# Two 1250-row tables moved from gather to one-hot lookup, with the engine schedules of the tower reordered to match

A Trainium2 kernel in raw Bass, reviewed for correctness before it was run.

## The reference

~~~python
import numpy as np
import jax
import jax.numpy as jnp
def _softmax(x, axis=-1):
    return jax.nn.softmax(x, axis=axis)
def _gelu(x):
    return jax.nn.gelu(x, approximate=True)
def _silu(x):
    return jax.nn.silu(x)
def _sigmoid(x):
    return jax.nn.sigmoid(x)
def _layernorm(x, axis=-1, eps=1e-05):
    m = jnp.mean(x, axis=axis, keepdims=True)
    v = jnp.var(x, axis=axis, keepdims=True)
    return (x - m) / jnp.sqrt(v + eps)
def _scatter_add(tgt, idx, src, axis=0):
    return tgt.at[idx].add(src)
def _segment_sum(src, seg, n):
    return jax.ops.segment_sum(src, seg, n)
kernel_name = 'mk_dlrm_tower_d1_rec_r8_e07e4a'
def setup_inputs(seed: int=0):
    np.random.seed(seed)
    _w = jnp.asarray
    def _rec_inputs():
        import jax
        import jax.numpy as jnp
        _tk = jax.random.key(seed)
        dense_ctx = jax.random.normal(jax.random.fold_in(_tk, 190), (512, 16), jnp.float32)
        ids = jnp.stack([jax.random.randint(jax.random.fold_in(_tk, 200 + f), (512,), 0, v, jnp.int32) for f, v in enumerate([1250, 12500, 1250, 1250, 1000, 1000, 1000, 12500, 12500, 125000, 1000, 1250, 12500, 12500, 1000, 1250, 12500, 1250, 1000, 1250, 12500, 12500, 1000, 1000, 1000, 1250, 1250])], axis=1)
        tbl_0 = 0.05 * jax.random.normal(jax.random.fold_in(_tk, 500 + 0), (1250, 128), jnp.float32)
        tbl_1 = 0.05 * jax.random.normal(jax.random.fold_in(_tk, 500 + 1), (12500, 128), jnp.float32)
        tbl_2 = 0.05 * jax.random.normal(jax.random.fold_in(_tk, 500 + 2), (1250, 128), jnp.float32)
        tbl_3 = 0.05 * jax.random.normal(jax.random.fold_in(_tk, 500 + 3), (1250, 128), jnp.float32)
        tbl_4 = 0.05 * jax.random.normal(jax.random.fold_in(_tk, 500 + 4), (1000, 128), jnp.float32)
        tbl_5 = 0.05 * jax.random.normal(jax.random.fold_in(_tk, 500 + 5), (1000, 128), jnp.float32)
        tbl_6 = 0.05 * jax.random.normal(jax.random.fold_in(_tk, 500 + 6), (1000, 128), jnp.float32)
        tbl_7 = 0.05 * jax.random.normal(jax.random.fold_in(_tk, 500 + 7), (12500, 128), jnp.float32)
        tbl_8 = 0.05 * jax.random.normal(jax.random.fold_in(_tk, 500 + 8), (12500, 128), jnp.float32)
        tbl_9 = 0.05 * jax.random.normal(jax.random.fold_in(_tk, 500 + 9), (125000, 128), jnp.float32)
        tbl_10 = 0.05 * jax.random.normal(jax.random.fold_in(_tk, 500 + 10), (1000, 128), jnp.float32)
        tbl_11 = 0.05 * jax.random.normal(jax.random.fold_in(_tk, 500 + 11), (1250, 128), jnp.float32)
        tbl_12 = 0.05 * jax.random.normal(jax.random.fold_in(_tk, 500 + 12), (12500, 128), jnp.float32)
        tbl_13 = 0.05 * jax.random.normal(jax.random.fold_in(_tk, 500 + 13), (12500, 128), jnp.float32)
        tbl_14 = 0.05 * jax.random.normal(jax.random.fold_in(_tk, 500 + 14), (1000, 128), jnp.float32)
        tbl_15 = 0.05 * jax.random.normal(jax.random.fold_in(_tk, 500 + 15), (1250, 128), jnp.float32)
        tbl_16 = 0.05 * jax.random.normal(jax.random.fold_in(_tk, 500 + 16), (12500, 128), jnp.float32)
        tbl_17 = 0.05 * jax.random.normal(jax.random.fold_in(_tk, 500 + 17), (1250, 128), jnp.float32)
        tbl_18 = 0.05 * jax.random.normal(jax.random.fold_in(_tk, 500 + 18), (1000, 128), jnp.float32)
        tbl_19 = 0.05 * jax.random.normal(jax.random.fold_in(_tk, 500 + 19), (1250, 128), jnp.float32)
        tbl_20 = 0.05 * jax.random.normal(jax.random.fold_in(_tk, 500 + 20), (12500, 128), jnp.float32)
        tbl_21 = 0.05 * jax.random.normal(jax.random.fold_in(_tk, 500 + 21), (12500, 128), jnp.float32)
        tbl_22 = 0.05 * jax.random.normal(jax.random.fold_in(_tk, 500 + 22), (1000, 128), jnp.float32)
        tbl_23 = 0.05 * jax.random.normal(jax.random.fold_in(_tk, 500 + 23), (1000, 128), jnp.float32)
        tbl_24 = 0.05 * jax.random.normal(jax.random.fold_in(_tk, 500 + 24), (1000, 128), jnp.float32)
        tbl_25 = 0.05 * jax.random.normal(jax.random.fold_in(_tk, 500 + 25), (1250, 128), jnp.float32)
        tbl_26 = 0.05 * jax.random.normal(jax.random.fold_in(_tk, 500 + 26), (1250, 128), jnp.float32)
        _rk = jax.random.fold_in(_tk, 7)
        W_top1 = 0.0521996 * jax.random.normal(jax.random.fold_in(_tk, 801), (367, 512), jnp.float32)
        W_top2 = 0.0441942 * jax.random.normal(jax.random.fold_in(_tk, 802), (512, 256), jnp.float32)
        W_top3 = 0.0625 * jax.random.normal(jax.random.fold_in(_tk, 803), (256, 1), jnp.float32)
        b_top1 = jnp.zeros((512,), jnp.float32)
        b_top2 = jnp.zeros((256,), jnp.float32)
        return (dense_ctx, ids, tbl_0, tbl_1, tbl_2, tbl_3, tbl_4, tbl_5, tbl_6, tbl_7, tbl_8, tbl_9, tbl_10, tbl_11, tbl_12, tbl_13, tbl_14, tbl_15, tbl_16, tbl_17, tbl_18, tbl_19, tbl_20, tbl_21, tbl_22, tbl_23, tbl_24, tbl_25, tbl_26, W_top1, b_top1, W_top2, b_top2, W_top3)
    dense_ctx, ids, tbl_0, tbl_1, tbl_2, tbl_3, tbl_4, tbl_5, tbl_6, tbl_7, tbl_8, tbl_9, tbl_10, tbl_11, tbl_12, tbl_13, tbl_14, tbl_15, tbl_16, tbl_17, tbl_18, tbl_19, tbl_20, tbl_21, tbl_22, tbl_23, tbl_24, tbl_25, tbl_26, W_top1, b_top1, W_top2, b_top2, W_top3 = _rec_inputs()
    def _L0_rec_setup():
        import jax, jax.numpy as jnp
        import numpy as np
        key = jax.random.key(seed)
        B, F, D = (2048, 27, 128)
        inputs = jax.random.normal(key, (B, F, D), dtype=jnp.float32)
        return {'inputs': inputs, 'num_feas': F}
    _L0_rec_all = _L0_rec_setup()
    _L0_rec_in = {k: v for k, v in _L0_rec_all.items() if k in ()}
    del _L0_rec_all
    return {'dense_ctx': dense_ctx, 'ids': ids, 'tbl_0': tbl_0, 'tbl_1': tbl_1, 'tbl_2': tbl_2, 'tbl_3': tbl_3, 'tbl_4': tbl_4, 'tbl_5': tbl_5, 'tbl_6': tbl_6, 'tbl_7': tbl_7, 'tbl_8': tbl_8, 'tbl_9': tbl_9, 'tbl_10': tbl_10, 'tbl_11': tbl_11, 'tbl_12': tbl_12, 'tbl_13': tbl_13, 'tbl_14': tbl_14, 'tbl_15': tbl_15, 'tbl_16': tbl_16, 'tbl_17': tbl_17, 'tbl_18': tbl_18, 'tbl_19': tbl_19, 'tbl_20': tbl_20, 'tbl_21': tbl_21, 'tbl_22': tbl_22, 'tbl_23': tbl_23, 'tbl_24': tbl_24, 'tbl_25': tbl_25, 'tbl_26': tbl_26, 'W_top1': W_top1, 'b_top1': b_top1, 'W_top2': W_top2, 'b_top2': b_top2, 'W_top3': W_top3}
def reference(dense_ctx, ids, tbl_0, tbl_1, tbl_2, tbl_3, tbl_4, tbl_5, tbl_6, tbl_7, tbl_8, tbl_9, tbl_10, tbl_11, tbl_12, tbl_13, tbl_14, tbl_15, tbl_16, tbl_17, tbl_18, tbl_19, tbl_20, tbl_21, tbl_22, tbl_23, tbl_24, tbl_25, tbl_26, W_top1, b_top1, W_top2, b_top2, W_top3):
    import jax
    import jax.numpy as jnp
    def _L0_rec_ref(inputs, num_feas):
        import jax, jax.numpy as jnp
        import numpy as np
        dot_products = jnp.einsum('bnd,bmd->bnm', inputs, inputs)
        r, c = np.tril_indices(num_feas, k=-1)
        flat_interactions = dot_products[:, c, r]
        return flat_interactions
    e = jnp.stack([tbl_0[ids[:, 0]], tbl_1[ids[:, 1]], tbl_2[ids[:, 2]], tbl_3[ids[:, 3]], tbl_4[ids[:, 4]], tbl_5[ids[:, 5]], tbl_6[ids[:, 6]], tbl_7[ids[:, 7]], tbl_8[ids[:, 8]], tbl_9[ids[:, 9]], tbl_10[ids[:, 10]], tbl_11[ids[:, 11]], tbl_12[ids[:, 12]], tbl_13[ids[:, 13]], tbl_14[ids[:, 14]], tbl_15[ids[:, 15]], tbl_16[ids[:, 16]], tbl_17[ids[:, 17]], tbl_18[ids[:, 18]], tbl_19[ids[:, 19]], tbl_20[ids[:, 20]], tbl_21[ids[:, 21]], tbl_22[ids[:, 22]], tbl_23[ids[:, 23]], tbl_24[ids[:, 24]], tbl_25[ids[:, 25]], tbl_26[ids[:, 26]]], axis=1)
    z = _L0_rec_ref(e, 27)
    z = z.reshape(z.shape[0], -1)
    h = jnp.concatenate([z, dense_ctx], axis=1)
    h = jnp.maximum(h @ W_top1 + b_top1, 0.0)
    h = jnp.maximum(h @ W_top2 + b_top2, 0.0)
    y = h @ W_top3
    return y
_drawn_inputs = setup_inputs
def setup_inputs(seed=0):
    import zlib
    import numpy as np
    out = dict(_drawn_inputs(seed))
    spreads = {'b_top1': (0.0, 0.1), 'b_top2': (0.0, 0.1)}
    factors = {}
    for name, (base, spread) in spreads.items():
        noise = np.random.default_rng([zlib.crc32(name.encode()), seed]).standard_normal(out[name].shape)
        drawn = base * np.exp(spread * noise) if base else spread * noise
        out[name] = jnp.asarray(drawn.astype(out[name].dtype))
    for name, factor in factors.items():
        out[name] = (out[name] * factor).astype(out[name].dtype)
    return out
~~~

## The kernel before

This version passed the check below.

~~~python
import numpy as np
import concourse.bass as bass
from concourse import mybir
from contextlib import ExitStack
B = 512
F = 27
D = 128
ND = 16
H1, H2 = 512, 256
P = 128
T = B // P
SLOT = 32
GS = P // SLOT
GROUPS = P // GS
UNIT = 8
GB = 3
HS = 2
HM = HS * SLOT
HN = HS * F
UNITS = GROUPS // UNIT
BANK = 512
HALF = (F - 1) // 2
MERGED = HALF + 1
TURNED = HALF * SLOT
ROWS = HALF * F + HALF
KC = 3
KL = ROWS - (KC - 1) * P
assert 0 < KL and KL + ND <= P
ROWS_OH = 1000
CH = 8
CR = ROWS_OH // CH
CA = CR // 16 * 16
ACT_C = CH - 1
ONEHOT = [4, 5, 6, 10, 14, 18, 22, 23, 24]
X = len(ONEHOT)
NT = 4
GATHERED = [f for f in range(F) if f not in ONEHOT]
NG = len(GATHERED)
ORDER = ONEHOT + GATHERED
TRANS = 4
TG = [(a, min(a + TRANS, NG)) for a in range(0, NG, TRANS)]
NTG = len(TG)
EB = 3
MC = H1 // P
MC2 = H2 // P
WARM = 11
TURN_BUSY = 2
BETWEEN = [0, 1, 1, 1, 1, 1, 1, 1, 1]
EARLY_TR = sum(BETWEEN)
assert len(BETWEEN) == X
def fill_order():
    groups = [("tr", t, g) for t in range(T) for g in range(NTG)]
    order = []
    for n in range(X):
        order.append(("oh", n))
        order += groups[:BETWEEN[n]]
        groups = groups[BETWEEN[n]:]
    return order + groups
def tower(nc, ids, ids_t, dense_t, tbls, w1, w2, cols, pick, y):
    fp32, f32r, i32 = mybir.dt.float32, mybir.dt.float32r, mybir.dt.int32
    ALU = mybir.AluOpType
    ACT = mybir.ActivationFunctionType
    FILLS = fill_order()
    FILL_NO = {w: i for i, w in enumerate(FILLS)}
    EARLY = FILLS[:X + EARLY_TR]
    def bank(i):
        return i % 4 if i < len(EARLY) else i % 2
    def before(i):
        return next((j for j in range(i - 1, -1, -1) if bank(j) == bank(i)), None)
    def taker(i):
        return "act" if i < len(EARLY) or i % 2 else "dve"
    def taken_of(i):
        return sum(taker(j) == taker(i) for j in range(i + 1))
    with ExitStack() as ctx:
        def sb(name, shape, dt=fp32):
            return ctx.enter_context(nc.sbuf_tensor(name, shape, dt))
        def pb(name, shape):
            return ctx.enter_context(nc.psum_tensor(name, shape, fp32))
        def sem(name):
            return ctx.enter_context(nc.semaphore(name))
        ids_sb = sb("ids_sb", [P, T, F], i32)
        ids_bc = sb("ids_bc", [P, NT, B], i32)
        table = sb("table", [CR, NT, CH * D])
        high = sb("high", [CR, 2, CH * D], f32r)
        low = sb("low", [CR, 2, CH * D], f32r)
        onehot = sb("onehot", [CR, 2, CH, B], f32r)
        row_int = sb("row_int", [P, CH], i32)
        row_no = sb("row_no", [P, CH])
        emb = sb("emb", [P, EB, NG, D])
        embT = sb("embT", [P, T, P, SLOT])
        ident = sb("ident", [P, P])
        prod = sb("prod", [P, 2, GROUPS, MERGED])
        pairs = sb("pairs", [P, 2, TURNED])
        pairsT = sb("pairsT", [P, T, KC, P])
        pick_sb = sb("pick_sb", [P, 3, MERGED], i32)
        w1_sb = sb("w1_sb", [P, KC, H1])
        w2_sb = sb("w2_sb", [P, MC, H2])
        cols_sb = sb("cols_sb", [P, MC + 2 * MC2])
        b1_sb = cols_sb[:, 0:MC]
        b2_sb = cols_sb[:, MC:MC + MC2]
        w3_sb = cols_sb[:, MC + MC2:MC + 2 * MC2]
        h1 = sb("h1", [P, MC, P])
        h2 = sb("h2", [P, MC2, P])
        y_sb = sb("y_sb", [1, B])
        fill = pb("fill", [P, 4, BANK])
        gram = [pb(f"gram{i}", [P, BANK]) for i in range(GB)]
        gram = [g[:, 0:UNIT * HN].rearrange("p (g j) -> p g j", j=HN) for g in gram]
        layer = [fill[:, 2 + i, :] for i in range(2)]
        sums3 = pb("sums3", [1, P])[:]
        ids_in = sem("ids_in")
        idsbc_in = [sem(f"idsbc_in{n}") for n in range(X)]
        table_in = [sem(f"table_in{n}") for n in range(X)]
        w_in = sem("w_in")
        gathered = [[sem(f"gathered{t}_{g}") for g in range(NTG)] for t in range(T)]
        row_made = sem("row_made")
        row_ready = sem("row_ready")
        ident_zero = sem("ident_zero")
        ident_ready = sem("ident_ready")
        zeros_ready = sem("zeros_ready")
        onehot_v = sem("onehot_v")
        distance_ready = sem("distance_ready")
        onehot_a = sem("onehot_a")
        high_ready = sem("high_ready")
        low_ready = sem("low_ready")
        filled = sem("filled")
        taken_v = sem("taken_v")
        taken_a = sem("taken_a")
        gram_ready = sem("gram_ready")
        prod_a = sem("prod_a")
        merged = sem("merged")
        columns_ready = sem("columns_ready")
        pairs_ready = sem("pairs_ready")
        turned = sem("turned")
        pairsT_a = sem("pairsT_a")
        pairsT_v = sem("pairsT_v")
        layer1_ready = sem("layer1_ready")
        h1_a = sem("h1_a")
        h1_v = sem("h1_v")
        layer2_ready = sem("layer2_ready")
        h2_a = sem("h2_a")
        h2_v = sem("h2_v")
        layer3_ready = sem("layer3_ready")
        y_ready = sem("y_ready")
        y_out = sem("y_out")
        block = ctx.enter_context(nc.Block())
        @block.sync
        def _(sp):
            def load_onehot(n):
                f = ONEHOT[n]
                if n >= NT:
                    sp.wait_ge(filled, FILL_NO[("oh", n - NT)] + 1)
                sp.dma_start(ids_bc[:, n % NT, :], ids_t[f:f + 1, :].broadcast_to([P, B])).then_inc(idsbc_in[n], 16)
                rows = tbls[f].rearrange("(p c) d -> p (c d)", c=CH)
                sp.dma_start(table[0:CA, n % NT, :], rows[0:CA]).then_inc(table_in[n], 16)
                sp.dma_start(table[CA:CR, n % NT, :], rows[CA:CR]).then_inc(table_in[n], 16)
            sp.dma_start(ids_sb[:], ids.rearrange("(t p) f -> p t f", p=P)).then_inc(ids_in, 16)
            for n in range(NT):
                load_onehot(n)
            sp.dma_start(w1_sb[:], w1).then_inc(w_in, 16)
            sp.dma_start(w2_sb[:], w2.rearrange("(c p) n -> p c n", p=P)).then_inc(w_in, 16)
            sp.dma_start(cols_sb[:], cols).then_inc(w_in, 16)
            sp.dma_start(pick_sb[:], pick).then_inc(w_in, 16)
            sp.dma_start(pairsT[KL:KL + ND, :, KC - 1, :], dense_t.rearrange("n (t b) -> n t b", t=T)).then_inc(w_in, 16)
            for n in range(NT, X):
                load_onehot(n)
            sp.wait_ge(y_ready, T)
            sp.dma_start(y, y_sb[:, :]).then_inc(y_out, 16)
            sp.wait_ge(y_out, 16)
        @block.gpsimd
        def _(pool):
            nc.gpsimd.iota(row_int[:], pattern=[[1, CH]], base=0, channel_multiplier=CH).then_inc(row_made, 1)
            nc.gpsimd.memset(ident[:], 0.0).then_inc(ident_zero, 1)
            pool.wait_ge(ident_zero, 1)
            nc.gpsimd.affine_select(out=ident[:], in_=ident[:], compare_op=ALU.not_equal, fill=1.0, base=0,
                                    pattern=[[-1, P]], channel_multiplier=1).then_inc(ident_ready, 1)
            pool.wait_ge(ids_in, 16)
            for t in range(T):
                for g, (a, e) in enumerate(TG):
                    if t >= EB:
                        pool.wait_ge(filled, FILL_NO[("tr", t - EB, g)] + 1)
                    for n in range(a, e):
                        f = GATHERED[n]
                        nc.gpsimd.indirect_dma_start(
                            out=emb[:, t % EB, n, :], out_offset=None, in_=tbls[f],
                            in_offset=bass.IndirectOffsetOnAxis(ap=ids_sb[:, t, f:f + 1], axis=0),
                        ).then_inc(gathered[t][g], 16)
        def take_fill(eng, copy, taken, what):
            i = FILL_NO[what]
            eng.wait_ge(filled, i + 1)
            if what[0] == "oh":
                copy(embT[:, :, :, what[1]].rearrange("p t b -> p (t b)"), fill[:, bank(i), :]).then_inc(taken, 1)
            else:
                _, t, g = what
                a, e = TG[g]
                copy(embT[:, t, :, X + a:X + e],
                     fill[:, bank(i), 0:(e - a) * P].rearrange("p (n b) -> p b n", b=P)).then_inc(taken, 1)
        @block.vector
        def _(dve):
            def make_onehot(n):
                if n >= 2:
                    dve.wait_ge(filled, FILL_NO[("oh", n - 2)] + 1)
                dve.wait_ge(idsbc_in[n], 16)
                for c in range(ACT_C):
                    nc.vector.tensor_scalar(onehot[:, n % 2, c, :], ids_bc[0:CR, n % NT, :], row_no[0:CR, c:c + 1],
                                            None, ALU.is_equal).then_inc(onehot_v, 1)
                dve.wait_ge(high_ready, 2 * n + 2)
                nc.vector.tensor_tensor(low[:, n % 2, :], table[:, n % NT, :], high[:, n % 2, :].bitcast(fp32),
                                        ALU.subtract).then_inc(low_ready, 1)
            def take_transposes(*groups):
                for t, g in groups:
                    if taker(FILL_NO[("tr", t, g)]) == "dve":
                        take_fill(dve, nc.vector.tensor_copy, taken_v, ("tr", t, g))
            def take_products(t, u):
                i = t * UNITS + u
                dve.wait_ge(prod_a, i + 1)
                for k, col in enumerate((HALF, F, F + HALF)):
                    if k > 0:
                        dve.wait_ge(merged, 3 * i + k)
                    nc.vector.copy_predicated(prod[:, t % 2, u * UNIT:(u + 1) * UNIT, :],
                                              pick_sb[:, k, :].unsqueeze(1).broadcast_to([P, UNIT, MERGED]),
                                              gram[i % GB][:, :, col:col + MERGED]).then_inc(merged, 1)
            def turn(t):
                dve.wait_ge(merged, 3 * UNITS * (t + 1))
                if t >= 2:
                    dve.wait_ge(turned, t - 1)
                by_column = prod[:, t % 2, :, :].rearrange("p g c -> p c g")
                nc.vector.transpose(pairs[:, t % 2, :].rearrange("p (i c) -> p c i", c=HALF),
                                    by_column[:, 0:HALF, :]).then_inc(columns_ready, 1)
                dve.wait_ge(columns_ready, t + 1)
                nc.vector.transpose(pairs[:, t % 2, HALF * F:HALF * F + SLOT],
                                    by_column[:, HALF, :]).then_inc(pairs_ready, 1)
            def take_turned(t):
                dve.wait_ge(turned, t + 1)
                nc.vector.tensor_copy(pairsT[0:KL, t, KC - 1, :], layer[1][0:KL, 0:P]).then_inc(pairsT_v, 1)
            def take_layer1(t):
                dve.wait_ge(layer1_ready, 2 * t + 2)
                if t > 0:
                    dve.wait_ge(layer2_ready, 2 * t)
                for m in (2, 3):
                    nc.vector.tensor_scalar(h1[:, m, :], layer[1][:, (m - 2) * P:(m - 1) * P], b1_sb[:, m:m + 1],
                                            0.0, ALU.add, ALU.max).then_inc(h1_v, 1)
            def take_layer2(t):
                dve.wait_ge(layer2_ready, 2 * t + 2)
                if t > 0:
                    dve.wait_ge(layer3_ready, t)
                nc.vector.tensor_scalar(h2[:, 1, :], layer[1][:, 0:P], b2_sb[:, 1:2], 0.0, ALU.add,
                                        ALU.max).then_inc(h2_v, 1)
            def take_layer3(t):
                dve.wait_ge(layer3_ready, t + 1)
                nc.vector.tensor_copy(y_sb[:, t * P:(t + 1) * P].rearrange("o (g s) -> o s g", s=GS),
                                      sums3.rearrange("o (s g) -> o s g", s=GS)).then_inc(y_ready, 1)
            nc.vector.memset(embT[:, :, :, F:SLOT].rearrange("p t b s -> p (t b) s"), 0.0).then_inc(zeros_ready, 1)
            dve.wait_ge(row_made, 1)
            nc.vector.tensor_copy(row_no[:], row_int[:]).then_inc(row_ready, 1)
            dve.wait_ge(row_ready, 1)
            for n in range(X):
                make_onehot(n)
            dve.wait_ge(w_in, 80)
            dve.wait_ge(zeros_ready, 1)
            for u in range(UNITS):
                take_products(0, u)
            turn(0)
            take_transposes((1, 3), (1, 4))
            take_turned(0)
            for u in range(UNITS):
                take_products(1, u)
            turn(1)
            take_layer1(0)
            take_transposes((2, 0))
            take_layer2(0)
            take_turned(1)
            take_transposes((2, 1))
            take_layer3(0)
            take_layer1(1)
            take_transposes((2, 2))
            take_layer2(1)
            take_transposes((2, 3))
            take_layer3(1)
            take_transposes((2, 4))
            for u in range(UNITS):
                take_products(2, u)
            turn(2)
            take_transposes((3, 0), (3, 1))
            take_turned(2)
            take_transposes((3, 2))
            take_layer1(2)
            take_transposes((3, 3))
            take_layer2(2)
            take_layer3(2)
            take_transposes((3, 4))
            for u in range(UNITS):
                take_products(3, u)
            turn(3)
            take_turned(3)
            take_layer1(3)
            take_layer2(3)
            take_layer3(3)
        @block.scalar
        def _(act):
            def take_transposes(*groups):
                for t, g in groups:
                    if taker(FILL_NO[("tr", t, g)]) == "act":
                        take_fill(act, nc.scalar.copy, taken_a, ("tr", t, g))
            def take_products(t, u):
                i = t * UNITS + u
                act.wait_ge(gram_ready, i + 1)
                if t >= 2 and u == 0:
                    act.wait_ge(pairs_ready, t - 1)
                nc.scalar.copy(prod[:, t % 2, u * UNIT:(u + 1) * UNIT, :],
                               gram[i % GB][:, :, 0:MERGED]).then_inc(prod_a, 1)
            def take_turned(t):
                act.wait_ge(turned, t + 1)
                nc.scalar.copy(pairsT[:, t, 0:2, :],
                               layer[0][:, 0:2 * P].rearrange("p (k b) -> p k b", k=2)).then_inc(pairsT_a, 1)
            def take_layer1(t):
                act.wait_ge(layer1_ready, 2 * t + 1)
                if t > 0:
                    act.wait_ge(layer2_ready, 2 * t)
                for m in (0, 1):
                    nc.scalar.activation(h1[:, m, :], layer[0][:, m * P:(m + 1) * P], ACT.Relu,
                                         bias=b1_sb[:, m:m + 1]).then_inc(h1_a, 1)
            def take_layer2(t):
                act.wait_ge(layer2_ready, 2 * t + 1)
                if t > 0:
                    act.wait_ge(layer3_ready, t)
                nc.scalar.activation(h2[:, 0, :], layer[0][:, 0:P], ACT.Relu, bias=b2_sb[:, 0:1]).then_inc(h2_a, 1)
            def onehot_chunk(n):
                if n >= 2:
                    act.wait_ge(filled, FILL_NO[("oh", n - 2)] + 1)
                act.wait_ge(idsbc_in[n], 16)
                chunk = onehot[:, n % 2, ACT_C, :]
                nc.scalar.activation(chunk, ids_bc[0:CR, n % NT, :], ACT.Abs, bias=row_no[0:CR, ACT_C:ACT_C + 1],
                                     scale=-1.0).then_inc(distance_ready, 1)
                act.wait_ge(distance_ready, n + 1)
                nc.scalar.activation(chunk, chunk.bitcast(fp32), ACT.Relu, bias=1.0, scale=-1.0).then_inc(onehot_a, 1)
            def round_table(n):
                act.wait_ge(table_in[n], 32)
                if n >= 2:
                    act.wait_ge(filled, FILL_NO[("oh", n - 2)] + 1)
                half = CH * D // 2
                for a in (0, half):
                    nc.scalar.copy(high[:, n % 2, a:a + half], table[:, n % NT, a:a + half]).then_inc(high_ready, 1)
            act.wait_ge(row_ready, 1)
            onehot_chunk(0)
            round_table(0)
            onehot_chunk(1)
            round_table(1)
            act.wait_ge(zeros_ready, 1)
            for what in EARLY:
                take_fill(act, nc.scalar.copy, taken_a, what)
                if what[0] == "oh" and what[1] + 2 < X:
                    round_table(what[1] + 2)
                    onehot_chunk(what[1] + 2)
            act.wait_ge(w_in, 80)
            act.wait_ge(zeros_ready, 1)
            for u in range(UNITS):
                take_products(0, u)
            take_transposes((1, 3), (1, 4))
            take_turned(0)
            for u in range(UNITS):
                take_products(1, u)
            take_layer1(0)
            take_transposes((2, 0))
            take_layer2(0)
            take_turned(1)
            take_transposes((2, 1))
            take_layer1(1)
            take_transposes((2, 2))
            take_layer2(1)
            take_transposes((2, 3), (2, 4))
            for u in range(UNITS):
                take_products(2, u)
            take_transposes((3, 0), (3, 1))
            take_turned(2)
            take_transposes((3, 2))
            take_layer1(2)
            take_transposes((3, 3))
            take_layer2(2)
            take_transposes((3, 4))
            for u in range(UNITS):
                take_products(3, u)
            take_turned(3)
            take_layer1(3)
            take_layer2(3)
        @block.tensor
        def _(pe):
            def bank_free(i):
                j = before(i)
                if j is not None:
                    pe.wait_ge(taken_v if taker(j) == "dve" else taken_a, taken_of(j))
            def one_hot(n):
                i = FILL_NO[("oh", n)]
                bank_free(i)
                for c in range(CH):
                    if c % (CH // 2) == 0:
                        pe.wait_ge(high_ready, 2 * n + 1 + c // (CH // 2))
                    if c == ACT_C:
                        pe.wait_ge(onehot_a, n + 1)
                    else:
                        pe.wait_ge(onehot_v, n * ACT_C + c + 1)
                    nc.tensor.matmul(fill[:, bank(i), :], high[:, n % 2, c * D:(c + 1) * D], onehot[:, n % 2, c, :],
                                     start=(c == 0), stop=False)
                pe.wait_ge(low_ready, n + 1)
                for c in range(CH):
                    last = nc.tensor.matmul(fill[:, bank(i), :], low[:, n % 2, c * D:(c + 1) * D],
                                            onehot[:, n % 2, c, :], start=False, stop=(c == CH - 1))
                last.then_inc(filled, 1)
            def transposes(t, g):
                i = FILL_NO[("tr", t, g)]
                bank_free(i)
                a, e = TG[g]
                pe.wait_ge(gathered[t][g], 16 * (e - a))
                for n in range(a, e):
                    last = nc.tensor.transpose(fill[:, bank(i), (n - a) * P:(n - a + 1) * P], emb[:, t % EB, n, :],
                                               ident[:])
                last.then_inc(filled, 1)
            def products(t, u):
                i = t * UNITS + u
                if u == 0:
                    last_fill = max(FILL_NO[("tr", t, NTG - 1)], FILL_NO[("oh", X - 1)])
                    for j in (last_fill - 1, last_fill):
                        pe.wait_ge(taken_v if taker(j) == "dve" else taken_a, taken_of(j))
                if i >= GB:
                    pe.wait_ge(merged, 3 * (i - GB + 1))
                for g in range(UNIT):
                    for h in range(GS // HS):
                        b = (u * UNIT + g) * GS + HS * h
                        pair = embT[:, t, b:b + HS, :]
                        last = nc.tensor.matmul(gram[i % GB][HM * h:HM * (h + 1), g, :],
                                                pair.rearrange("p b s -> p (b s)"), pair[:, :, 0:F],
                                                start=True, stop=True)
                last.then_inc(gram_ready, 1)
            def turn(t):
                pe.wait_ge(pairs_ready, t + 1)
                if t == 0:
                    pe.wait_ge(taken_a, len(EARLY))
                else:
                    pe.wait_ge(h2_a, t)
                    pe.wait_ge(h2_v, t)
                for k in range(KC):
                    rows = KL if k == KC - 1 else P
                    last = nc.tensor.transpose(layer[k // 2][0:rows, k % 2 * P:(k % 2 + 1) * P],
                                               pairs[:, t % 2, k * P:k * P + rows], ident[:])
                last.then_inc(turned, 1)
            def layer1(t, ms):
                pe.wait_ge(pairsT_a, t + 1)
                pe.wait_ge(pairsT_v, t + 1)
                for m in ms:
                    for k in range(KC):
                        rows = KL + ND if k == KC - 1 else P
                        last = nc.tensor.matmul(layer[m // 2][:, m % 2 * P:(m % 2 + 1) * P],
                                                w1_sb[0:rows, k, m * P:(m + 1) * P], pairsT[0:rows, t, k, :],
                                                start=(k == 0), stop=(k == KC - 1))
                last.then_inc(layer1_ready, 1)
            def layer2(t):
                for m2 in range(MC2):
                    if m2 == 1:
                        pe.wait_ge(h1_v, 2 * t + 2)
                    for m in range(MC):
                        pe.wait_ge(h1_a if m < 2 else h1_v, 2 * t + (2 if m2 == 0 and m < 2 else m % 2 + 1))
                        last = nc.tensor.matmul(layer[m2][:, 0:P], w2_sb[:, m, m2 * P:(m2 + 1) * P], h1[:, m, :],
                                                start=(m == 0), stop=(m == MC - 1))
                    last.then_inc(layer2_ready, 1)
            def layer3(t):
                pe.wait_ge(h2_v, t + 1)
                pe.wait_ge(h2_a, t + 1)
                if t > 0:
                    pe.wait_ge(y_ready, t)
                for m2 in range(MC2):
                    last = nc.tensor.matmul(sums3, w3_sb[:, m2:m2 + 1], h2[:, m2, :],
                                            start=(m2 == 0), stop=(m2 == MC2 - 1))
                last.then_inc(layer3_ready, 1)
            def keep_busy(b, count):
                for _ in range(count):
                    nc.tensor.matmul(fill[:, b, :].rearrange("p (r c) -> p r c", r=4), ident[:],
                                     ident[:].unsqueeze(1).broadcast_to([P, 4, P]), start=True, stop=True)
            pe.wait_ge(ident_ready, 1)
            keep_busy(3, WARM)
            for what in EARLY:
                if what[0] == "oh":
                    one_hot(what[1])
                else:
                    transposes(what[1], what[2])
            pe.wait_ge(zeros_ready, 1)
            for u in range(UNITS):
                products(0, u)
            transposes(1, 3)
            transposes(1, 4)
            pe.wait_ge(w_in, 80)
            turn(0)
            for u in range(UNITS):
                products(1, u)
            layer1(0, (0, 1))
            layer1(0, (2, 3))
            transposes(2, 0)
            layer2(0)
            turn(1)
            transposes(2, 1)
            layer3(0)
            layer1(1, (0, 1))
            layer1(1, (2, 3))
            transposes(2, 2)
            layer2(1)
            transposes(2, 3)
            layer3(1)
            transposes(2, 4)
            for u in range(UNITS):
                products(2, u)
            transposes(3, 0)
            transposes(3, 1)
            turn(2)
            transposes(3, 2)
            layer1(2, (0, 1))
            layer1(2, (2, 3))
            transposes(3, 3)
            layer2(2)
            layer3(2)
            transposes(3, 4)
            for u in range(UNITS):
                products(3, u)
            keep_busy(0, TURN_BUSY)
            turn(3)
            layer1(3, (0, 1))
            layer1(3, (2, 3))
            layer2(3)
            layer3(3)
def kernel(**inputs):
    import concourse.bacc as bacc
    from concourse.bass_utils import run_bass_kernel_spmd as run
    nc = bacc.Bacc("TRN2", target_bir_lowering=False, num_devices=1)
    arrays = {}
    def give(name, a):
        a = np.ascontiguousarray(a)
        arrays[name] = a
        return nc.dram_tensor(name, a.shape, mybir.dt.from_np(a.dtype), kind="ExternalInput").ap()
    w_top1 = np.asarray(inputs["W_top1"])
    w1 = np.zeros((KC * P, H1), w_top1.dtype)
    pick = np.zeros((GS, SLOT, 3, MERGED), np.int32)
    pick[1::HS, :, 1] = 1
    for j in range(F):
        c = j if j < HALF else j - HALF
        for i in ((j + r) % F for r in range(1, HALF + 1)):
            hi, lo = max(ORDER[i], ORDER[j]), min(ORDER[i], ORDER[j])
            w1[HALF * F + i if c == HALF else HALF * i + c] = w_top1[hi * (hi - 1) // 2 + lo]
            pick[0::HS, i, 0, c] = j >= HALF
            pick[1::HS, i, 2, c] = j >= HALF
    w1[ROWS:ROWS + ND] = w_top1[F * (F - 1) // 2:]
    w1 = w1.reshape(KC, P, H1).transpose(1, 0, 2)
    ids = give("ids_dram", inputs["ids"])
    ids_t = give("ids_t_dram", np.asarray(inputs["ids"]).T)
    dense = np.asarray(inputs["dense_ctx"]).T.reshape(ND, T, GROUPS, GS).transpose(0, 1, 3, 2)
    dense_t = give("dense_t_dram", dense.reshape(ND, B))
    tbls = [give(f"tbl_{f}_dram", inputs[f"tbl_{f}"]) for f in range(F)]
    w1 = give("w1_dram", w1)
    w2 = give("w2_dram", inputs["W_top2"])
    columns = [np.asarray(inputs[n]).reshape(-1, P) for n in ("b_top1", "b_top2", "W_top3")]
    cols = give("cols_dram", np.concatenate(columns).T)
    pick = give("pick_dram", pick.reshape(P, 3, MERGED))
    y = nc.dram_tensor("y_dram", (B, 1), mybir.dt.float32, kind="ExternalOutput").ap()
    tower(nc, ids, ids_t, dense_t, tbls, w1, w2, cols, pick, y.rearrange("b o -> o b"))
    r = run(nc, [arrays], core_ids=[0])
    return r.results[0]["y_dram"]
~~~

## The change

Features 0 and 2 leave the indirect-gather path and join the one-hot matmul path, so each table now carries its own chunk count (8 or 10 rows per partition) and uses the row-number vector for that count. Sixteen gathered features remain, in four transpose groups per batch tile, and nine of the sixteen groups run between or right after the one-hot fills. The pick mask gets its own semaphore and the weight loads move behind the table loads. Products of tiles 1 and 2 are issued before the turn and layers of tiles 0 and 1, so that TensorE has work while the other engines evacuate.

~~~diff
--- before.py
+++ after.py
@@ -25,15 +25,18 @@
 ROWS = HALF * F + HALF
 KC = 3
 KL = ROWS - (KC - 1) * P
 assert 0 < KL and KL + ND <= P
-ROWS_OH = 1000
-CH = 8
-CR = ROWS_OH // CH
+CR = 125
 CA = CR // 16 * 16
-ACT_C = CH - 1
-ONEHOT = [4, 5, 6, 10, 14, 18, 22, 23, 24]
+ROWS_OH = {4: 1000, 5: 1000, 6: 1000, 0: 1250, 10: 1000, 14: 1000, 18: 1000, 2: 1250, 22: 1000, 23: 1000, 24: 1000}
+ONEHOT = list(ROWS_OH)
 X = len(ONEHOT)
+CHS = [r // CR for r in ROWS_OH.values()]
+CHM = max(CHS)
+KINDS = sorted(set(CHS))
+ACT_CS = X * [1]
+DVE_CS = [ch - a for ch, a in zip(CHS, ACT_CS)]
 NT = 4
 GATHERED = [f for f in range(F) if f not in ONEHOT]
 NG = len(GATHERED)
 ORDER = ONEHOT + GATHERED
@@ -42,11 +45,11 @@
 NTG = len(TG)
 EB = 3
 MC = H1 // P
 MC2 = H2 // P
-WARM = 11
+WARM = 8
 TURN_BUSY = 2
-BETWEEN = [0, 1, 1, 1, 1, 1, 1, 1, 1]
+BETWEEN = [0, 1, 1, 0, 1, 1, 1, 1, 1, 1, 1]
 EARLY_TR = sum(BETWEEN)
 assert len(BETWEEN) == X
 def fill_order():
     groups = [("tr", t, g) for t in range(T) for g in range(NTG)]
@@ -79,14 +82,15 @@
         def sem(name):
             return ctx.enter_context(nc.semaphore(name))
         ids_sb = sb("ids_sb", [P, T, F], i32)
         ids_bc = sb("ids_bc", [P, NT, B], i32)
-        table = sb("table", [CR, NT, CH * D])
-        high = sb("high", [CR, 2, CH * D], f32r)
-        low = sb("low", [CR, 2, CH * D], f32r)
-        onehot = sb("onehot", [CR, 2, CH, B], f32r)
-        row_int = sb("row_int", [P, CH], i32)
-        row_no = sb("row_no", [P, CH])
+        table = sb("table", [CR, NT, CHM * D])
+        high = sb("high", [CR, 2, CHM * D], f32r)
+        low = sb("low", [CR, 2, CHM * D], f32r)
+        onehot = sb("onehot", [CR, 2, CHM, B], f32r)
+        row_int = sb("row_int", [P, len(KINDS), CHM], i32)
+        row_nos = sb("row_nos", [P, len(KINDS), CHM])
+        first = sb("first", [1, 1])
         emb = sb("emb", [P, EB, NG, D])
         embT = sb("embT", [P, T, P, SLOT])
         ident = sb("ident", [P, P])
         prod = sb("prod", [P, 2, GROUPS, MERGED])
@@ -109,12 +113,14 @@
         sums3 = pb("sums3", [1, P])[:]
         ids_in = sem("ids_in")
         idsbc_in = [sem(f"idsbc_in{n}") for n in range(X)]
         table_in = [sem(f"table_in{n}") for n in range(X)]
+        pick_in = sem("pick_in")
         w_in = sem("w_in")
         gathered = [[sem(f"gathered{t}_{g}") for g in range(NTG)] for t in range(T)]
         row_made = sem("row_made")
         row_ready = sem("row_ready")
+        first_done = sem("first_done")
         ident_zero = sem("ident_zero")
         ident_ready = sem("ident_ready")
         zeros_ready = sem("zeros_ready")
         onehot_v = sem("onehot_v")
@@ -149,27 +155,29 @@
                 f = ONEHOT[n]
                 if n >= NT:
                     sp.wait_ge(filled, FILL_NO[("oh", n - NT)] + 1)
                 sp.dma_start(ids_bc[:, n % NT, :], ids_t[f:f + 1, :].broadcast_to([P, B])).then_inc(idsbc_in[n], 16)
-                rows = tbls[f].rearrange("(p c) d -> p (c d)", c=CH)
-                sp.dma_start(table[0:CA, n % NT, :], rows[0:CA]).then_inc(table_in[n], 16)
-                sp.dma_start(table[CA:CR, n % NT, :], rows[CA:CR]).then_inc(table_in[n], 16)
+                rows = tbls[f].rearrange("(p c) d -> p (c d)", c=CHS[n])
+                size = CHS[n] * D
+                sp.dma_start(table[0:CA, n % NT, 0:size], rows[0:CA]).then_inc(table_in[n], 16)
+                sp.dma_start(table[CA:CR, n % NT, 0:size], rows[CA:CR]).then_inc(table_in[n], 16)
             sp.dma_start(ids_sb[:], ids.rearrange("(t p) f -> p t f", p=P)).then_inc(ids_in, 16)
             for n in range(NT):
+                load_onehot(n)
+            sp.dma_start(pick_sb[:], pick).then_inc(pick_in, 16)
+            for n in range(NT, X):
                 load_onehot(n)
             sp.dma_start(w1_sb[:], w1).then_inc(w_in, 16)
             sp.dma_start(w2_sb[:], w2.rearrange("(c p) n -> p c n", p=P)).then_inc(w_in, 16)
             sp.dma_start(cols_sb[:], cols).then_inc(w_in, 16)
-            sp.dma_start(pick_sb[:], pick).then_inc(w_in, 16)
             sp.dma_start(pairsT[KL:KL + ND, :, KC - 1, :], dense_t.rearrange("n (t b) -> n t b", t=T)).then_inc(w_in, 16)
-            for n in range(NT, X):
-                load_onehot(n)
             sp.wait_ge(y_ready, T)
             sp.dma_start(y, y_sb[:, :]).then_inc(y_out, 16)
             sp.wait_ge(y_out, 16)
         @block.gpsimd
         def _(pool):
-            nc.gpsimd.iota(row_int[:], pattern=[[1, CH]], base=0, channel_multiplier=CH).then_inc(row_made, 1)
+            for k, ch in enumerate(KINDS):
+                nc.gpsimd.iota(row_int[:, k, :], pattern=[[1, CHM]], base=0, channel_multiplier=ch).then_inc(row_made, 1)
             nc.gpsimd.memset(ident[:], 0.0).then_inc(ident_zero, 1)
             pool.wait_ge(ident_zero, 1)
             nc.gpsimd.affine_select(out=ident[:], in_=ident[:], compare_op=ALU.not_equal, fill=1.0, base=0,
                                     pattern=[[-1, P]], channel_multiplier=1).then_inc(ident_ready, 1)
@@ -183,8 +191,11 @@
                         nc.gpsimd.indirect_dma_start(
                             out=emb[:, t % EB, n, :], out_offset=None, in_=tbls[f],
                             in_offset=bass.IndirectOffsetOnAxis(ap=ids_sb[:, t, f:f + 1], axis=0),
                         ).then_inc(gathered[t][g], 16)
+        def row_no(n, c):
+            k = KINDS.index(CHS[n])
+            return row_nos[0:CR, k, c:c + 1]
         def take_fill(eng, copy, taken, what):
             i = FILL_NO[what]
             eng.wait_ge(filled, i + 1)
             if what[0] == "oh":
@@ -199,14 +210,15 @@
             def make_onehot(n):
                 if n >= 2:
                     dve.wait_ge(filled, FILL_NO[("oh", n - 2)] + 1)
                 dve.wait_ge(idsbc_in[n], 16)
-                for c in range(ACT_C):
-                    nc.vector.tensor_scalar(onehot[:, n % 2, c, :], ids_bc[0:CR, n % NT, :], row_no[0:CR, c:c + 1],
+                for c in range(DVE_CS[n]):
+                    nc.vector.tensor_scalar(onehot[:, n % 2, c, :], ids_bc[0:CR, n % NT, :], row_no(n, c),
                                             None, ALU.is_equal).then_inc(onehot_v, 1)
                 dve.wait_ge(high_ready, 2 * n + 2)
-                nc.vector.tensor_tensor(low[:, n % 2, :], table[:, n % NT, :], high[:, n % 2, :].bitcast(fp32),
-                                        ALU.subtract).then_inc(low_ready, 1)
+                size = CHS[n] * D
+                nc.vector.tensor_tensor(low[:, n % 2, 0:size], table[:, n % NT, 0:size],
+                                        high[:, n % 2, 0:size].bitcast(fp32), ALU.subtract).then_inc(low_ready, 1)
             def take_transposes(*groups):
                 for t, g in groups:
                     if taker(FILL_NO[("tr", t, g)]) == "dve":
                         take_fill(dve, nc.vector.tensor_copy, taken_v, ("tr", t, g))
@@ -249,46 +261,44 @@
                 dve.wait_ge(layer3_ready, t + 1)
                 nc.vector.tensor_copy(y_sb[:, t * P:(t + 1) * P].rearrange("o (g s) -> o s g", s=GS),
                                       sums3.rearrange("o (s g) -> o s g", s=GS)).then_inc(y_ready, 1)
             nc.vector.memset(embT[:, :, :, F:SLOT].rearrange("p t b s -> p (t b) s"), 0.0).then_inc(zeros_ready, 1)
-            dve.wait_ge(row_made, 1)
-            nc.vector.tensor_copy(row_no[:], row_int[:]).then_inc(row_ready, 1)
+            dve.wait_ge(row_made, len(KINDS))
+            nc.vector.tensor_copy(row_nos[:], row_int[:]).then_inc(row_ready, 1)
             dve.wait_ge(row_ready, 1)
             for n in range(X):
                 make_onehot(n)
-            dve.wait_ge(w_in, 80)
+            dve.wait_ge(pick_in, 16)
             dve.wait_ge(zeros_ready, 1)
             for u in range(UNITS):
                 take_products(0, u)
             turn(0)
-            take_transposes((1, 3), (1, 4))
+            for u in range(UNITS):
+                take_products(1, u)
             take_turned(0)
-            for u in range(UNITS):
-                take_products(1, u)
             turn(1)
+            dve.wait_ge(w_in, 64)
             take_layer1(0)
-            take_transposes((2, 0))
+            take_transposes((2, 1))
             take_layer2(0)
+            take_transposes((2, 2))
+            take_transposes((2, 3))
+            take_layer3(0)
+            for u in range(UNITS):
+                take_products(2, u)
             take_turned(1)
-            take_transposes((2, 1))
-            take_layer3(0)
+            turn(2)
             take_layer1(1)
-            take_transposes((2, 2))
+            take_transposes((3, 0))
             take_layer2(1)
-            take_transposes((2, 3))
             take_layer3(1)
-            take_transposes((2, 4))
-            for u in range(UNITS):
-                take_products(2, u)
-            turn(2)
-            take_transposes((3, 0), (3, 1))
             take_turned(2)
+            take_layer1(2)
+            take_transposes((3, 1))
+            take_layer2(2)
             take_transposes((3, 2))
-            take_layer1(2)
+            take_layer3(2)
             take_transposes((3, 3))
-            take_layer2(2)
-            take_layer3(2)
-            take_transposes((3, 4))
             for u in range(UNITS):
                 take_products(3, u)
             turn(3)
             take_turned(3)
@@ -327,21 +337,25 @@
             def onehot_chunk(n):
                 if n >= 2:
                     act.wait_ge(filled, FILL_NO[("oh", n - 2)] + 1)
                 act.wait_ge(idsbc_in[n], 16)
-                chunk = onehot[:, n % 2, ACT_C, :]
-                nc.scalar.activation(chunk, ids_bc[0:CR, n % NT, :], ACT.Abs, bias=row_no[0:CR, ACT_C:ACT_C + 1],
-                                     scale=-1.0).then_inc(distance_ready, 1)
-                act.wait_ge(distance_ready, n + 1)
-                nc.scalar.activation(chunk, chunk.bitcast(fp32), ACT.Relu, bias=1.0, scale=-1.0).then_inc(onehot_a, 1)
+                for c in range(DVE_CS[n], CHS[n]):
+                    nc.scalar.activation(onehot[:, n % 2, c, :], ids_bc[0:CR, n % NT, :], ACT.Abs, bias=row_no(n, c),
+                                         scale=-1.0).then_inc(distance_ready, 1)
+                for c in range(DVE_CS[n], CHS[n]):
+                    act.wait_ge(distance_ready, sum(ACT_CS[:n]) + c - DVE_CS[n] + 1)
+                    chunk = onehot[:, n % 2, c, :]
+                    nc.scalar.activation(chunk, chunk.bitcast(fp32), ACT.Relu, bias=1.0,
+                                         scale=-1.0).then_inc(onehot_a, 1)
             def round_table(n):
                 act.wait_ge(table_in[n], 32)
                 if n >= 2:
                     act.wait_ge(filled, FILL_NO[("oh", n - 2)] + 1)
-                half = CH * D // 2
+                half = CHS[n] * D // 2
                 for a in (0, half):
                     nc.scalar.copy(high[:, n % 2, a:a + half], table[:, n % NT, a:a + half]).then_inc(high_ready, 1)
             act.wait_ge(row_ready, 1)
+            nc.scalar.activation(first[:], row_nos[0:1, 0, 0:1], ACT.Abs).then_inc(first_done, 1)
             onehot_chunk(0)
             round_table(0)
             onehot_chunk(1)
             round_table(1)
@@ -350,34 +364,31 @@
                 take_fill(act, nc.scalar.copy, taken_a, what)
                 if what[0] == "oh" and what[1] + 2 < X:
                     round_table(what[1] + 2)
                     onehot_chunk(what[1] + 2)
-            act.wait_ge(w_in, 80)
-            act.wait_ge(zeros_ready, 1)
             for u in range(UNITS):
                 take_products(0, u)
-            take_transposes((1, 3), (1, 4))
+            for u in range(UNITS):
+                take_products(1, u)
             take_turned(0)
-            for u in range(UNITS):
-                take_products(1, u)
+            act.wait_ge(w_in, 64)
             take_layer1(0)
-            take_transposes((2, 0))
+            take_transposes((2, 1))
             take_layer2(0)
+            take_transposes((2, 2))
+            take_transposes((2, 3))
+            for u in range(UNITS):
+                take_products(2, u)
             take_turned(1)
-            take_transposes((2, 1))
             take_layer1(1)
-            take_transposes((2, 2))
+            take_transposes((3, 0))
             take_layer2(1)
-            take_transposes((2, 3), (2, 4))
-            for u in range(UNITS):
-                take_products(2, u)
-            take_transposes((3, 0), (3, 1))
             take_turned(2)
+            take_layer1(2)
+            take_transposes((3, 1))
+            take_layer2(2)
             take_transposes((3, 2))
-            take_layer1(2)
             take_transposes((3, 3))
-            take_layer2(2)
-            take_transposes((3, 4))
             for u in range(UNITS):
                 take_products(3, u)
             take_turned(3)
             take_layer1(3)
@@ -390,21 +401,22 @@
                     pe.wait_ge(taken_v if taker(j) == "dve" else taken_a, taken_of(j))
             def one_hot(n):
                 i = FILL_NO[("oh", n)]
                 bank_free(i)
-                for c in range(CH):
-                    if c % (CH // 2) == 0:
-                        pe.wait_ge(high_ready, 2 * n + 1 + c // (CH // 2))
-                    if c == ACT_C:
-                        pe.wait_ge(onehot_a, n + 1)
+                ch = CHS[n]
+                for c in range(ch):
+                    if c % (ch // 2) == 0:
+                        pe.wait_ge(high_ready, 2 * n + 1 + c // (ch // 2))
+                    if c >= DVE_CS[n]:
+                        pe.wait_ge(onehot_a, sum(ACT_CS[:n]) + c - DVE_CS[n] + 1)
                     else:
-                        pe.wait_ge(onehot_v, n * ACT_C + c + 1)
+                        pe.wait_ge(onehot_v, sum(DVE_CS[:n]) + c + 1)
                     nc.tensor.matmul(fill[:, bank(i), :], high[:, n % 2, c * D:(c + 1) * D], onehot[:, n % 2, c, :],
                                      start=(c == 0), stop=False)
                 pe.wait_ge(low_ready, n + 1)
-                for c in range(CH):
+                for c in range(ch):
                     last = nc.tensor.matmul(fill[:, bank(i), :], low[:, n % 2, c * D:(c + 1) * D],
-                                            onehot[:, n % 2, c, :], start=False, stop=(c == CH - 1))
+                                            onehot[:, n % 2, c, :], start=False, stop=(c == ch - 1))
                 last.then_inc(filled, 1)
             def transposes(t, g):
                 i = FILL_NO[("tr", t, g)]
                 bank_free(i)
@@ -483,40 +495,35 @@
                     transposes(what[1], what[2])
             pe.wait_ge(zeros_ready, 1)
             for u in range(UNITS):
                 products(0, u)
-            transposes(1, 3)
-            transposes(1, 4)
-            pe.wait_ge(w_in, 80)
+            for u in range(UNITS):
+                products(1, u)
             turn(0)
-            for u in range(UNITS):
-                products(1, u)
+            pe.wait_ge(w_in, 64)
             layer1(0, (0, 1))
             layer1(0, (2, 3))
-            transposes(2, 0)
+            transposes(2, 1)
             layer2(0)
+            transposes(2, 2)
+            transposes(2, 3)
+            layer3(0)
+            for u in range(UNITS):
+                products(2, u)
             turn(1)
-            transposes(2, 1)
-            layer3(0)
             layer1(1, (0, 1))
             layer1(1, (2, 3))
-            transposes(2, 2)
+            transposes(3, 0)
             layer2(1)
-            transposes(2, 3)
             layer3(1)
-            transposes(2, 4)
-            for u in range(UNITS):
-                products(2, u)
-            transposes(3, 0)
-            transposes(3, 1)
             turn(2)
-            transposes(3, 2)
             layer1(2, (0, 1))
             layer1(2, (2, 3))
+            transposes(3, 1)
+            layer2(2)
+            transposes(3, 2)
+            layer3(2)
             transposes(3, 3)
-            layer2(2)
-            layer3(2)
-            transposes(3, 4)
             for u in range(UNITS):
                 products(3, u)
             keep_busy(0, TURN_BUSY)
             turn(3)
~~~

## The check

The check is the build for the chip, then a run in the instruction-level simulator with its race detector on. The run must end, and the outputs must be finite and agree with the reference within bounds. The ways it can end:

A. it passes
B. a data race: two accesses to the same memory (SBUF, PSUM or DRAM) that nothing orders, a PSUM bank conflict among them
C. a semaphore race: a wait that different increments can meet, or an increment or clear that is not ordered with a wait and can change what the wait sees
D. deadlock or hang: instructions wait on each other for ever, whether the build finds the cycle, the simulator stops, or the run times out
E. NaN or inf turns up in an output or on the way
F. wrong values: finite, but they differ from the reference by more than the check allows
G. a read of memory that was never written or still holds another tile's data, or an access out of bounds
H. the build refuses the kernel: no space, an operand or instruction that the hardware rules do not allow, or a check of the builder such as low-precision accumulation
I. the chip stops the program with an error

## The review, before the run

**Constants.** `CHS` is [8,8,8,10,8,8,8,10,8,8,8], with X=11, NG=16, NTG=4 and `EARLY_TR`=9. `EARLY` has 20 fills and 7 follow, 27 in all. The late fills are (2,1)=20, (2,2)=21, (2,3)=22 and (3,0)..(3,3)=23..26.

**Order of `filled`.** TensorE issues the late groups as 20..26 in exactly that order, so `FILL_NO + 1` stays a valid count. VectorE takes 20, 22, 24, 26 and ScalarE takes 21, 23, 25. Both lists call every group, and `taker` filters them.

**Fill banks.** Fill 20 (bank 0) waits for fill 16 and fill 21 (bank 1) for fill 17, both on `taken_a`. Later fills wait two back. Layers live in banks 2 and 3, and `pe.wait_ge(taken_a, len(EARLY))` waits for 20 before `turn(0)`. `keep_busy(0, TURN_BUSY)` follows `products(3)`, which already waited for fills 25 and 26.

**embT before products.**
- t=0 and t=1 wait for fills 17 and 18, both taken by ScalarE, which takes in order.
- t=2 waits for `taken_a` 21 and `taken_v` 2.
- t=3 waits for `taken_a` 23 and `taken_v` 4.

All groups are covered.

**Variable chunks.** The halves of `high` are 512 or 640 columns, and `c % (ch // 2) == 0` asks for the second at c=4 or c=5. `onehot_v` is waited at `sum(DVE_CS[:n]) + c + 1`, and `onehot_a` and `distance_ready` at n+1. All match the increments. Chunk 7 of a slot changes writer between n=1, 3 and 5. Each new writer waits for `filled` of n-2, which comes after TensorE waited for the old writer. Only `0:size` of `table`, `high` and `low` is read, so the unwritten tail is never touched.

**Row numbers.** The two iotas give p·8+c and p·10+c, matching `"(p c) d -> p (c d)"`. VectorE waits for `row_made` of `len(KINDS)`=2. 1250/10 is 125 partitions. `first` is written and never read; its input is ready after `row_ready`.

**Loads.** `w_in` now has four DMAs and is waited at 64 by all three consumers. `pick_in` has one and is waited at 16. Table slots are refilled after `filled` of n-4. Weights are queued after load 10, which needs only fill 10, so no cycle forms.

**pairsT.** `take_turned(0)` now runs before the `w_in` wait and is unordered with the dense DMA. ScalarE writes t=0 chunks 0 and 1. VectorE writes partitions 0..107 of chunk 2. The DMA writes partitions 108..123 of chunk 2. These are disjoint, and TensorE waits for `w_in` before `layer1(0)`.

**Deadlock walk.** `products(1, 3)` needs `merged` ≥ 15, which VectorE reaches after `turn(0)`, and that half needs nothing from TensorE's `turn(0)`. VectorE's `take_turned(0)` follows `products(1)` on both sides. `tr(2,3)` needs `taken_v` 1, taken before `take_layer2(0)`. `turn(1)` on TensorE needs `pairs_ready` 2, given before `take_layer1(0)`. `layer3(2)` needs `y_ready` 2, given before `take_turned(2)`. `tr(3,3)` needs `taken_v` 3, given before `take_layer2(2)`. Every wait is met by earlier work.

**prod, pairs, h1, h2, sums3.** The reuse waits (`pairs_ready`, `turned`, `layer2_ready`, `layer3_ready`, `y_ready`) keep their counts and hold in the new order.

**Values.** `ORDER` is unsorted, but `kernel` uses max and min of `ORDER` entries, so `w1` rows land correctly. A 1250-row one-hot has the same high/low split and one nonzero per column.

**Least trust: SBUF space.** The sum is about 209,950 bytes per partition: `embT` 65,536, `onehot` 40,960, `emb` 24,576, `table` 20,480, `high` and `low` 10,240 each, the rest about 37,900. The Trainium skill's SBUF page leaves about 208 KiB (212,992 bytes) after the descriptor scratch. Roughly 3,000 bytes remain, enough for padding and small constants. PSUM still uses 4+3+1 banks.

Chances: A 88, B 3, C 1, D 2, E 0.5, F 1, G 0.5, H 3.5, I 0.5.

Forecast: A

## The result

The version passed the check. It also gave the right result on a Trainium2 chip.

## Why

**Engine orders around `products(1)`.** This is the most delicate part, since three instruction lists had to move together. TensorE now issues `products(1, u)` before `turn(0)`. The last of these has i=7 and waits by `pe.wait_ge(merged, 3 * (i - GB + 1))` for 15. `products(0)` gives only 12, so VectorE must finish `take_products(1, 0)` first.

VectorE has that call after `turn(0)` and before `take_turned(0)`, and ScalarE also places its products of tile 1 before `take_turned(0)`. All three can proceed.

Had VectorE kept the old place of `take_turned(0)`, the order would have been:
- VectorE: `take_turned(0)`, then `take_products(1, 0)`.
- TensorE: `products(1, 3)`, then `turn(0)`.

VectorE would wait for `turned` 1, which stands behind TensorE's wait for `merged` 15, which stands behind VectorE's own wait. That is a deadlock (not run). Tile 2 has the same pattern: `products(2)` precedes `turn(1)` on TensorE, and both takers finish their products of tile 2 before `take_turned(1)`.

**Unequal chunk counts.** `DVE_CS` is [7,7,7,9,7,7,7,9,7,7,7]. TensorE waits at `sum(DVE_CS[:n]) + c + 1`, so the item at n=4 (feature 10) starts from 30 and the item at n=8 (feature 22) from 60. The old form `n * ACT_C + c + 1` would start from 28 and 56, and a matmul could read a chunk before VectorE had written it (not run). The halves of `high` follow the size too: 640 columns for ten chunks, with the second wait at c=5.

**Split load semaphores.** `pick` left `w_in`, so four DMAs remain and the total is 64. All three waits say 64. A wait left at 80 could never be met (not run). VectorE needs the mask earlier and waits `dve.wait_ge(pick_in, 16)`.

**Row numbers.** Two iotas write `row_int`, and `dve.wait_ge(row_made, len(KINDS))` asks for both before the copy. They give 8p+c and 10p+c, which match `"(p c) d -> p (c d)"` with c=`CHS[n]`. A wait of 1 would leave the copy unordered with the second iota (not run).

**PSUM banks shared by fills and layers.** Fills 18 and 19 sit in banks 2 and 3, which are also `layer[0]` and `layer[1]`. `pe.wait_ge(taken_a, len(EARLY))` asks for all 20 takes before `turn(0)` writes there. The fill waits inside `products` of tiles 0 and 1 name only fills 17 and 18, so by themselves they do not ask for fill 19.

**embT.** Tile 2 waits for fills 21 and 22, and tile 3 for 25 and 26. Each taker works in order, so the two waits cover every earlier group.

**Loads beside evacuation.** `take_turned(0)` runs with no wait for the dense load. ScalarE writes chunks 0 and 1, VectorE writes partitions 0 to 107 of chunk 2, and the DMA writes 108 to 123 of that chunk, so they share no bytes.

**Space.** The tiles add up to 209,948 bytes per partition against about 208 KiB. One more chunk in `CHM` would add 8,192 bytes over `table`, `high`, `low` and `onehot`, which by this sum does not fit (not run).

The evidence is one passing run of this version in the simulator and a right result on the chip. No run with a part left out is shown, so the slips above rest on reading. Neither the numerical margin nor any change in speed is shown.

## On a chip

The check counts a PSUM bank conflict among its data races and found none, but a simulator pass is not a chip run; the Trainium skill's PSUM page says the chip does not arbitrate two engines on one bank and quadrant, and that it raises an error, mostly with wrong data. Here the result states that the chip run was right, which settles it for that run only; how near any two accesses came is not shown.

## The review in hindsight

The forecast of A was right. The step that decided it was the deadlock walk: "`products(1, 3)` needs `merged` ≥ 15, which VectorE reaches after `turn(0)`". It put a number on a wait that the new order of TensorE makes dangerous, and checked that "`take_turned(0)` follows `products(1)` on both sides". The semaphore counts for `w_in`, `onehot_v` and `row_made`, and the sum of SBUF bytes, covered other likely failures.

Two places were thinner. The paragraph on `prod`, `pairs`, `h1`, `h2` and `sums3` says the waits "hold in the new order" without working one trip. For `pairs`, VectorE's `turn(2)` waits for `turned` 1, and TensorE's `turn(0)` lies well before. The `emb` slots were not mentioned: gathers for tile 3 reuse slot 0 and wait for the matching tile 0 fill. Both hold.

## What to carry to other kernels

When work on one engine is moved ahead in a software pipeline, move the matching consumer calls on every other engine, and test the order with the ring's wait count at the last unit before the moved call. When items of a loop stop being the same size, recount every wait written as n times a constant, and use the sum of the true counts where the increments per item now differ (`high_ready` still gets two per table, so its `2 * n` stays). When a DMA leaves a shared semaphore, recount the total at every wait, and add up the SBUF bytes again after any tile grows.
